# A change to a kernel

A Trainium2 kernel in raw Bass. Each change is traced through the code before it is run; then its result is given, and at the end why.

## The inputs

The reference program's inputs, by name, type and shape:

~~~text
x: float32 [8, 128, 512]
itok_B_3_7: int32 [8]
itok_Bx16_0_63: int32 [8, 16]
itok_B_207_1644: int32 [8]
L0_cond_weight: float32 [8, 512, 512]
L0_attn_wq: float32 [512, 512]
L0_attn_wk: float32 [512, 128]
L0_attn_wv: float32 [512, 128]
L0_attn_wo: float32 [512, 512]
L0_cond2_Wq: float32 [4096, 512]
L0_cond2_Wk: float32 [1024, 512]
L0_cond2_Wv: float32 [1024, 512]
L0_cond2_Wo: float32 [512, 4096]
L0_cond2_q_norm_w: float32 [128]
L0_cond2_k_norm_w: float32 [128]
L0_cond2_k_cache: float32 [64, 32, 8, 128]
L0_cond2_v_cache: float32 [64, 32, 8, 128]
L0_ffn_gate: float32 [8, 16]
L0_ffn_kernel: float32 [512, 512]
L0_ffn_bias: float32 [512]
L0_ffn_lora_A: float32 [16, 32, 512]
L0_ffn_lora_B: float32 [16, 512, 32]
L0_ffn_lora_A_shared: float32 [32, 512]
L0_ffn_lora_B_shared: float32 [512, 32]
~~~

## The kernel

This version passes the check below. Parts that the changes do not touch are left out, as marked.

~~~python
from contextlib import ExitStack
import numpy as np
import concourse.bass as bass
from concourse import mybir
F32 = mybir.dt.float32
R32 = mybir.dt.float32r
BF16 = mybir.dt.bfloat16
I32 = mybir.dt.int32
ALU = mybir.AluOpType
ACT = mybir.ActivationFunctionType
AX = mybir.AxisListType
P = 128
B = 8
D = 512
C = D // P
# ... lines 16 to 20 left out
H2, KV2, HD2 = 32, 8, 128
R2 = H2 // KV2
PAGES, PAGE, PAGES_ROW = 64, 32, 16
CACHED = PAGE * PAGES_ROW
KEYS = CACHED + P
KC = KEYS // P
SCALE2 = 1.0 / float(np.sqrt(HD2))
EPS = 1e-6
QC = R2 * HD2
WC = QC + 2 * HD2
GROUPS = KV2 * B
# ... lines 32 to 37 stand in the diff
MASKED = -1e30
# ... lines 39 to 43 left out
def build_program(nc, I, out):
    ctx = ExitStack()
    with ctx:
        def sb(name, shape, dt=F32, scope=ctx):
# ... lines 48 to 53 stand in the diff
        beff_dram = nc.dram_tensor("beff_dram", [GJ, B, LFLAT], F32, kind="Internal").ap()
        qk_dram = nc.dram_tensor("qk_dram", [2, 2, P, QCOLS + P], F32, kind="Internal").ap()
        bank = [ctx.enter_context(nc.psum_tensor(f"bank{i}", [P, 512], F32)) for i in range(4, 8)]
        pair = [ctx.enter_context(nc.psum_tensor(f"pair{i}", [P, 2, 512], F32)) for i in range(2)]
        b0, b1, b2, b3 = (pair[0][:, 0, :], pair[0][:, 1, :], pair[1][:, 0, :], pair[1][:, 1, :])
        b4, b5, b6, b7 = (t[:, :] for t in bank)
# ... lines 60 to 70 stand in the diff
        lw_h, lw_l = s1("lw_h", [P, C, D], R32), s1("lw_l", [P, C, D], R32)
        wa_h, wa_l = s1("wa_h", [P, C, QKV1], R32), s1("wa_l", [P, C, QKV1], R32)
        wo_h, wo_l = s1("wo_h", [P, R1, D], R32), s1("wo_l", [P, R1, D], R32)
        raw = ExitStack()
# ... lines 75 to 80 left out
        raw = ExitStack()
# ... lines 82 to 91 left out
        qst = [s1(f"qst{k}", [P, R1, PR1 * P], R32) for k in range(2)]
        kbd = [s1(f"kbd{k}", [P, PR1, 2, P], R32) for k in range(2)]
        vp = [s1(f"vp{k}", [P, KV1, 2 * HD1]) for k in range(3)]
        nm1 = [s1(f"nm1_{k}", [P, 4]) for k in range(3)]
        sum1 = [s1(f"sum1_{k}", [P, R1, KV1]) for k in range(2)]
        inv1 = s1("inv1", [P, H1, 1])
        inv_rows = invT[:, :].rearrange("p (h d) -> p h d", h=H1)
# ... lines 99 to 105 stand in the diff
        gate_bd = s1("gate_bd", [P, GJ * B])
# ... lines 107 to 116 left out
        s2 = lambda name, shape, dt=F32: sb(name, shape, dt, ph2)
        wg_h, wg_l, wog_h, wog_l, tabs = [], [], [], [], []
# ... lines 119 to 127 left out
        KT_h, KT_l = s2("KT_h", [P, KEYS], R32), s2("KT_l", [P, KEYS], R32)
        V_h, V_l = s2("V_h", [P, KC - 1, HD2], R32), s2("V_l", [P, KC - 1, HD2], R32)
        VN_h = [s2(f"VN_h{k}", [P, HD2], R32) for k in range(2)]
        VN_l = [s2(f"VN_l{k}", [P, HD2], R32) for k in range(2)]
# ... lines 132 to 148 stand in the diff
        kern_h, kern_l = s3("kern_h", [P, C, D], R32), s3("kern_l", [P, C, D], R32)
# ... lines 150 to 161 left out
        def ev(name):
            if name not in sem_of:
                sem_of[name] = sem(name)
            return sem_of[name]
        def since(e, name, n):
            if n >= 1:
                e.wait_ge(ev(name), n)
        def f32(ap):
            return ap.bitcast(F32)
        def flat(ap):
            return ap.rearrange("p a b -> p (a b)")
# ... lines 173 to 187 left out
        split_in = {i: [] for i in range(GROUPS)}
        for g in range(1, KV2):
            for c in range(C):
                split_in[B * (g - 1) + 1 + c].append((g, c, 0))
                split_in[B * (g - 1) + C + 1 + c].append((g, c, 1))
        def weight_buffers(g, kind):
# ... lines 194 to 199 stand in the diff
            def load_ids():
                e.dma_start(ids[:, :], I["lora_ids"]).then_inc(ev("ld_ids"), 16)
            def load_x_t(b):
                since(e, "x_split", b)
                e.dma_start(xr[:, :, :], I["x_t"][:, :, token_cols(b)]).then_inc(ev("ld_xr"), 16)
# ... lines 205 to 219 left out
            def load_weights1():
                for c in range(C):
                    e.dma_start(w_raw[:, c, :], I["w_qkv1"][:, c, :]).then_inc(ev(f"ld_wa_{c}"), 16)
            def load_lora_factor(m):
                since(e, "pe_leff", m - 1)
# ... lines 225 to 231 stand in the diff
            def store_lora_factor(m):
# ... lines 233 to 244 left out
            def load_x(b):
                since(e, "dv_x1", b - 1)
                e.dma_start(x_in[b % 2][:, :], I["x"][b, :, :]).then_inc(ev(f"ld_x{b % 2}"), 16)
            def store_kT(b):
                since(e, f"ld_qk{b % 2}", 192 * (b // 2))
                e.wait_ge(ev("dv_kT"), b + 1)
                for part, src in enumerate((qkT_h, qkT_l)):
# ... lines 252 to 258 stand in the diff
                        row = 64 * half + HD1 * n
                        src = qk_dram[b % 2, part, :, QCOLS:].rearrange("(r a d) t -> a d r t", a=2, d=HD1)
                        e.dma_start(f32(kbd[b % 2][row:row + HD1, :, half, :]), src[half, :, :, :])\
                            .then_inc(ev(f"ld_qk{b % 2}"), 16)
            def store_qT(b, part):
                e.wait_ge(ev(("ac_qT", "dv_qT")[part]), b + 1)
                e.dma_start(qk_dram[b % 2, part, :, 0:QCOLS], f32((qkT_h, qkT_l)[part][:, 0:QCOLS]))\
                    .then_inc(ev(f"st_qT{part}"), 16)
            def load_qT(b, part):
                e.wait_ge(ev(f"st_qT{part}"), 16 * (b + 1))
                for half in range(2):
                    for n in ((0, 1), (2,))[part]:
                        row = 64 * half + HD1 * n
                        src = qk_dram[b % 2, part, :, 0:QCOLS].rearrange("(a r d) n -> a d r n", a=2, d=HD1)
                        e.dma_start(f32(qst[b % 2][row:row + HD1, :, :]), src[half, :, :, :])\
                            .then_inc(ev(f"ld_qk{b % 2}"), 16)
# ... lines 275 to 281 stand in the diff
                    e.wait_ge(ev("pe_q1"), B)
                if i == 1:
                    phase1_done(e)
# ... lines 285 to 299 stand in the diff
                    e.wait_ge(ev("pe_q1"), B)
                since(e, f"po_wg{kind}", C * g + c)
                e.dma_start((wst, wost)[kind][:, :], (I["w_qkv2"], I["w_o2"])[kind][g, :, c, :])\
                    .then_inc(ev(f"ld_wg{kind}"), 16)
            def load_ffn():
                e.wait_ge(ev("pe_kv"), B * (KV2 - 1))
                e.wait_ge(ev("pe_wo2"), B * (KV2 - 1))
# ... lines 307 to 318 left out
            def load_ffn_b():
# ... lines 320 to 325 left out
                for b in range(B):
                    e.dma_start(b_eff[RANK:2 * RANK, b, :], I["b_shared"]).then_inc(ev("ld_b"), 16)
                    e.dma_start(b_eff[2 * RANK:2 * RANK + 1, b, :], I["bias"]).then_inc(ev("ld_b"), 16)
            def load_x1(b):
                if b == 0:
                    e.wait_ge(ev("dv_k_rope"), 2 * GROUPS)
                since(e, "dv_y", b - 1)
                e.dma_start(x1_in[b % 2][:, :], x1_dram[b, :, :]).then_inc(ev(f"ld_x1_{b % 2}"), 16)
            def store_y(b):
# ... lines 335 to 340 stand in the diff
            load_x_t(1)
# ... lines 342 to 346 left out
            e.dma_start(wo_raw[:, :, :], I["w_o1"]).then_inc(ev("ld_wo"), 16)
            load_kT(0)
            for part in range(2):
                store_qT(0, part)
            load_x_t(2)
# ... lines 352 to 358 stand in the diff
            e.dma_start(kw[:, :], I["k_norm_w"].partition_broadcast(P)).then_inc(ev("ld_small"), 16)
# ... lines 360 to 362 left out
            for n in range(TICKS):
# ... lines 364 to 384 left out
                if n in FACTORS_AT:
                    m = 1 + FACTORS_AT.index(n)
                    store_lora_factor(m)
                    if m == 1:
# ... lines 389 to 394 stand in the diff
                if n == STEPS - 5:
                    load_cache(0)
            phase1_done(e)
            load_cache(1)
# ... lines 399 to 404 stand in the diff
                    for g, c, kind in split_in[i + 1]:
                        load_weight(g, c, kind)
# ... lines 407 to 421 left out
        def pool_program(e):
            done = {"setup": 0, "nr": 0, "tab": 0}
            def link(ins, what):
                done[what] += 1
# ... lines 426 to 444 stand in the diff
                e.wait_ge(ev("po_wo1"), 1)
                e.tensor_tensor(wo_l[:, :, :], wo_raw[:, :, :], f32(wo_h[:, :, :]), ALU.subtract)\
# ... lines 447 to 456 left out
            def inverse_rows(b):
                e.wait_ge(ev("dv_inv1"), b + 1)
                since(e, "dv_on", b)
                e.tensor_copy(inv_rows[:, :, :], inv1[:, :, :].broadcast_to([P, H1, HD1])).then_inc(ev("po_inv"), 1)
            def oT_low(b):
                e.wait_ge(ev("ac_oT"), b + 1)
                since(e, "pe_wo1", b)
# ... lines 464 to 476 stand in the diff
                link(e.tensor_scalar(out=turns, in0=ang, scalar1=float(1 / (2 * np.pi)),
                                     scalar2=MAGIC_ROUND, op0=ALU.mult, op1=ALU.add), "tab")
# ... lines 479 to 484 left out
            def table(n):
# ... lines 486 to 493 left out
                for half in range(2):
                    f = cos if t == 0 else (ang, sin)[half]
                    part = half if t == 0 else 1 - half
                    e.tensor_tensor(tab[:, :, HALF * half:HALF * (half + 1)], f,
                                    w[:, HALF * part:HALF * (part + 1)].unsqueeze(1).broadcast_to([P, B, HALF]),
# ... lines 499 to 505 stand in the diff
                if 0 in steps:
                    e.wait_ge(ev("dv_guess"), 2 * (i + 1))
                for n in steps:
                    e.tensor_tensor(nr_t[:, :], rstd[:, :], rstd[:, :], ALU.mult).then_inc(ev("po_nr"), 1)
                    done["nr"] += 1
                    e.wait_ge(ev("po_nr"), done["nr"])
                    e.tensor_tensor(nr_t[:, :], nr_t[:, :], nr_x[:, :], ALU.mult).then_inc(ev("po_nr"), 1)
# ... lines 513 to 523 left out
                    else:
                        step.then_inc(ev("po_rstd"), 1)
                        e.wait_ge(ev("po_rstd"), 2 * i + 1)
# ... lines 527 to 540 stand in the diff
                    .then_inc(ev("po_norm"), 1)
# ... lines 542 to 553 left out
            for n in range(TICKS):
# ... lines 555 to 567 left out
                    table(b - 2)
# ... lines 569 to 586 stand in the diff
                n = i - FFN_AT
# ... lines 588 to 593 stand in the diff
            for k in range(2):
                e.memset(axT[k][2 * RANK:2 * RANK + 1, :], 1.0).then_inc(ev("po_ones"), 1)
        def vector_program(e):
            done = {"nr": 0}
            def link(ins, what):
                done[what] += 1
# ... lines 600 to 608 stand in the diff
# ... lines 609 to 647 left out
            def kT_low(b):
                since(e, "st_kT", 32 * b)
                e.wait_ge(ev("ac_kT"), b + 1)
                e.tensor_tensor(qkT_l[:, QCOLS:], b1[:, 0:P], f32(qkT_h[:, QCOLS:]), ALU.subtract).then_inc(ev("dv_kT"), 1)
            def qT_low(b):
                since(e, "st_qT1", 16 * b)
                e.wait_ge(ev("ac_qT"), b + 1)
                e.tensor_tensor(qkT_l[:, 0:QCOLS], b1, f32(qkT_h[:, 0:QCOLS]), ALU.subtract).then_inc(ev("dv_qT"), 1)
            def max1(n):
# ... lines 657 to 663 stand in the diff
                    e.tensor_tensor_reduce(out=p1[n % 3][:, j, :], in0=(b4, b5)[n % 2][:, P * j:P * (j + 1)],
# ... lines 665 to 681 left out
            def residual1(b):
# ... lines 683 to 686 left out
                e.tensor_tensor(x1[:, :], b2, x_in[b % 2][:, :], ALU.add).then_inc(ev("dv_x1"), 1)
            def x1T_low(b):
                e.wait_ge(ev("ac_x1T"), b + 1)
# ... lines 690 to 700 stand in the diff
                    .then_inc(ev("dv_vn"), 1)
            def rstd_guess(i):
                e.wait_ge(ev("ac_sq"), 5 * (i + 1))
                since(e, "po_rstd", 2 * i)
                e.tensor_scalar(out=nr_x[:, :], in0=ssq[:, :], scalar1=1.0 / HD2, scalar2=EPS,
                                op0=ALU.mult, op1=ALU.add).then_inc(ev("dv_nr_x"), 1)
# ... lines 707 to 710 left out
                e.tensor_scalar(out=rstd[:, :].bitcast(I32), in0=nr_i[:, :], scalar1=-1.0,
# ... lines 712 to 742 stand in the diff
            def new_kT_low(i):
# ... lines 744 to 753 stand in the diff
# ... lines 754 to 816 left out
            for n in range(TICKS):
# ... lines 818 to 837 left out
                if s == 0 and 0 <= b - 1 < B:
# ... lines 839 to 859 stand in the diff
# ... lines 860 to 868 left out
# ... lines 869 to 893 stand in the diff
                if nxt:
# ... lines 895 to 902 stand in the diff
# ... lines 903 to 907 left out
        def scalar_program(e):
# ... lines 909 to 920 left out
            def hT_high(b):
                since(e, "pe_q1", b)
                e.wait_ge(ev("pe_hT"), b + 1)
                e.activation(flat(hT_h[:, :, :]), b1, ACT.Copy).then_inc(ev("ac_hT"), 1)
            def kv1_out(b):
                k, v = b1[:, 0:KV1 * HD1], b1[:, KV1 * HD1:2 * KV1 * HD1]
                e.wait_ge(ev("pe_kv1"), b + 1)
# ... lines 928 to 934 stand in the diff
                                 v.rearrange("p (q a d) -> p q a d", a=2, d=HD1)[:, :, half, :], ACT.Copy)\
                        .then_inc(ev("ac_kv1"), 1)
            def q1_out(b):
                e.wait_ge(ev("pe_q1"), b + 1)
                since(e, "pe_hT", b + 1)
                e.activation(tok_sb[:, :], b0, ACT.Copy).then_inc(ev("ac_q1"), 1)
# ... lines 941 to 979 left out
            def squares(i):
                since(e, "dv_nr_x", i)
                e.wait_ge(ev("pe_q"), i + 1)
                for h in range(R2):
# ... lines 984 to 997 stand in the diff
                e.activation(QT_h[:, :], b1, ACT.Copy).then_inc(ev("ac_qt"), 1)
            def new_kT_high(i):
# ... lines 1000 to 1005 stand in the diff
                    since(e, "dv_inv2", 4 * i)
                e.activation(prob[:, h, :], prob[:, h, :], ACT.Exp, bias=nm2[:, h:h + 1],
                             scale=-1.0, accum_out=sum2[:, h:h + 1]).then_inc(ev("ac_exp2"), 1)
            def pT2_high(i, c):
                n = KC * i + c
                e.wait_ge(ev("pe_pt"), n + 1)
                since(e, "pe_pv", n - 2)
                e.activation(PT_h[n % 3][:, :], (b6, b7, b2)[n % 3], ACT.Copy).then_inc(ev("ac_pt"), 1)
# ... lines 1014 to 1049 left out
            for n in range(TICKS):
# ... lines 1051 to 1073 left out
                if 0 <= n - STEP_LAG < STEPS and (n - STEP_LAG) % 8 in EVICTED_BY_ACT:
# ... lines 1075 to 1080 stand in the diff
                    cached_kT_high(0)
# ... lines 1082 to 1087 stand in the diff
                exp2(i, 1)
                if prev:
                    o2_high(i - 1)
# ... lines 1091 to 1110 stand in the diff
            for b in range(1, B):
# ... lines 1112 to 1116 left out
        def tensor_program(e):
            def split_mm(o, pairs, part=0, parts=1):
                size = len(pairs) // parts
                for n in range(size * part, size * (part + 1)):
# ... lines 1121 to 1123 left out
                    last = e.matmul(o, al, bh, start=False, stop=(n == len(pairs) - 1))
# ... lines 1125 to 1129 left out
            def lora_factor(m):
# ... lines 1131 to 1134 left out
                for k in range(2):
                    last = e.matmul(b2[64 * k:64 * (k + 1), :], gate_bd[:, :], la[m % 2][:, 512 * k:512 * (k + 1)],
                                    start=True, stop=True)
                last.then_inc(ev("pe_leff"), 1)
            def cond(b, part):
# ... lines 1140 to 1144 left out
                for c in range(2 * part, 2 * part + 2):
# ... lines 1146 to 1149 left out
                    last = e.matmul(b0, xT_l[:, c, cols], lw_h[:, c, :], start=False, stop=(c == C - 1))
                if part == 1:
# ... lines 1152 to 1158 stand in the diff
# ... lines 1159 to 1164 left out
            def q1(b, first, end):
                e.wait_ge(ev("dv_hT"), b + 1)
                e.wait_ge(ev("ac_h"), b + 1)
                for c in range(first, end):
                    e.matmul(b0, hT_h[:, c, :], wa_h[:, c, 0:QCOLS], start=(c == 0), stop=False)
                    e.matmul(b0, hT_h[:, c, :], wa_l[:, c, 0:QCOLS], start=False, stop=False)
                    last = e.matmul(b0, hT_l[:, c, :], wa_h[:, c, 0:QCOLS], start=False, stop=(c == C - 1))
# ... lines 1172 to 1230 left out
            def proj(i, part):
# ... lines 1232 to 1241 left out
                if part < 2:
                    for c in range(2 * part, 2 * part + 2):
                        e.matmul(b4, xT_h[:, c, cols], wg_h[w][:, c, 0:QC], start=(c == 0), stop=False)
                        e.matmul(b4, xT_h[:, c, cols], wg_l[w][:, c, 0:QC], start=False, stop=False)
                        last = e.matmul(b4, xT_l[:, c, cols], wg_h[w][:, c, 0:QC], start=False, stop=(c == C - 1))
                    if part == 1:
                        last.then_inc(ev("pe_q"), 1)
                else:
                    since(e, "dv_o", i - 1)
# ... lines 1251 to 1269 stand in the diff
                last.then_inc(ev("pe_tq"), 1)
            def new_kT(i):
                e.wait_ge(ev("dv_q_rope"), 2 * (i + 1))
                e.wait_ge(ev("ac_sq"), 5 * (i + 1))
                e.wait_ge(ev("dv_k_scale"), i + 1)
                e.transpose(b4[:, 0:P], qk[:, R2, :, :].rearrange("p a d -> p (a d)"), ident[:, :])\
                    .then_inc(ev("pe_tkn"), 1)
# ... lines 1277 to 1283 stand in the diff
                if h >= 2:
                    since(e, "dv_s2", 4 * i + h - 1)
                hc = slice(P * h, P * (h + 1))
                for s in range(2):
# ... lines 1288 to 1293 left out
                    last = e.matmul(o, QT_l[:, hc], KT_h[:, ks2], start=False, stop=True)
# ... lines 1295 to 1390 left out
            for n in range(TICKS):
# ... lines 1392 to 1426 left out
                if n == STEPS:
                    proj(0, 0)
# ... lines 1429 to 1435 stand in the diff
            phase1_done(e)
            for i in range(GROUPS):
                nxt, prev = i + 1 < GROUPS, i > 0
# ... lines 1439 to 1443 left out
                scores2(i, 3)
# ... lines 1445 to 1451 stand in the diff
                p2T(i, 0)
# ... lines 1453 to 1462 stand in the diff
                pv(i, 2)
# ... lines 1464 to 1486 left out
def kernel(**inputs):
# ... lines 1488 to 1498 left out
    w_v = a["L0_cond2_Wv"].reshape(KV2, HD2, D)
# ... lines 1500 to 1511 stand in the diff
        "w_o1": chunks(wo1),
        "w_qkv2": w_qkv2,
# ... lines 1514 to 1520 stand in the diff
        "a_shared": chunks(a["L0_ffn_lora_A_shared"].T),
# ... lines 1522 to 1528 left out
    I = {k: nc.dram_tensor(f"in_{k}", v.shape, mybir.dt.from_np(v.dtype), kind="ExternalInput").ap()
# ... lines 1530 to 1534 left out
~~~

## The check

Each version is built for the chip and then run in the instruction-level simulator with its race detector on. The run must end, and the outputs must be finite and agree with the reference within bounds. A version can fail by a data race, a semaphore race, a deadlock, NaN or inf, wrong values, a read of memory that it has not written, or a refusal by the build. The simulator fills memory that was never written with NaN and refuses most reads of bytes that still belong to an earlier tile. The race detector takes semaphore waits and drains, with what follows from them, as order. Queue order serves between TensorE's matmuls and transposes, except in the row-tile case below; on another engine it does not order a compute instruction's write after an earlier compute instruction's read, whatever the distance. It also counts as data races, when nothing orders them, two engines on one PSUM bank and 32-partition quadrant, reads included; two matmuls from different row tiles of one tiling mode into one bank and quadrant; and two Pool instructions in which different Q7 cores both read or both write the same 16 partitions, the cores being counted from each operand's start partition. A wait on an engine's compute instruction covers its earlier compute instructions. Most reads of SBUF or PSUM bytes last written under another tensor's name are refused, padding included.

## Change 1, to the kernel above

~~~diff
--- before.py
+++ after.py
@@ -32,6 +32,9 @@
 HALF = HD2 // 2
 PR1 = KV1 // 2
 QCOLS = H1 * HD1
+PIECES = C
+PIECE = HD2 * PAGE // C
+PIECES1 = 6
 N_LORA, RANK = 16, 32
 GJ = 8
 LFLAT = D * RANK // GJ
@@ -48,6 +51,7 @@
             return scope.enter_context(nc.sbuf_tensor(name, shape, dt))
         def sem(name):
             return ctx.enter_context(nc.semaphore(name))
+        rows_dram = nc.dram_tensor("rows_dram", [KV2, B * PAGES_ROW, HD2 * PAGE], F32, kind="Internal").ap()
         x1_dram = nc.dram_tensor("x1_dram", [B, P, D], F32, kind="Internal").ap()
         tabs_dram = nc.dram_tensor("tabs_dram", [B, P, 4 * HD2], F32, kind="Internal").ap()
         aeff_dram = nc.dram_tensor("aeff_dram", [GJ, B, LFLAT], F32, kind="Internal").ap()
@@ -60,11 +64,13 @@
         xT_h = sb("xT_h", [P, C, B * P], R32)
         xT_l = sb("xT_l", [P, C, B * P], R32)
         ident = sb("ident", [P, P])
-        lens = sb("lens", [P, B])
-        page_ids = sb("page_ids", [1, B * PAGES_ROW], I32)
+        page_col = sb("page_col", [B * PAGES_ROW, 1], I32)
+        page_ids = sb("page_ids", [B, PAGES_ROW], I32)
         key_mask = sb("key_mask", [P, B, KEYS], BF16)
         acc2 = sb("acc2", [P, B, D])
-        kv = [sb(f"kv{k}", [P, CACHED // P, 2 * HD2]) for k in range(2)]
+        kv = [sb(f"kv{k}", [P, 2, CACHED]) for k in range(2)]
+        kT_in = [t[:, 0, :] for t in kv]
+        v_in = [t[:, 1, :].rearrange("p (c d) -> p c d", c=CACHED // P) for t in kv]
         ph1 = ExitStack()
         s1 = lambda name, shape, dt=F32: sb(name, shape, dt, ph1)
         lw_raw = s1("lw_raw", [P, C, D])
@@ -99,7 +105,7 @@
         causal = s1("causal", [P, P])
         ids = s1("ids", [1, B], I32)
         lens_i = s1("lens_i", [P, B], I32)
-        pos = s1("pos", [P, B])
+        lens, pos = s1("lens", [P, B]), s1("pos", [P, B])
         tok_no = s1("tok_no", [P, 1])
         inv_freq = s1("inv_freq", [P, HALF])
         qw, kw = s1("qw", [P, HD2]), s1("kw", [P, HD2])
@@ -132,17 +138,16 @@
         QT_h, QT_l = s2("QT_h", [P, QC], R32), s2("QT_l", [P, QC], R32)
         qk = s2("qk", [P, R2 + 1, 2, HALF])
         qk_sin = s2("qk_sin", [P, R2 + 1, 2, HALF])
-        sq_junk = s2("sq_junk", [P, R2 + 1, HD2])
-        ssq = s2("ssq", [P, R2 + 1])
-        nr_x, nr_t = s2("nr_x", [P, R2 + 1]), s2("nr_t", [P, R2 + 1])
+        sq_junk = s2("sq_junk", [P, R2, HD2])
+        stats = s2("stats", [P, 10, R2 + 1])
+        ssq, nr_x, nr_t, rstd = (stats[:, k, :] for k in range(4))
+        q_nscale = [stats[:, 4 + k, 0:R2] for k in range(2)]
+        nm2, sum2, inv2 = (stats[:, 6 + k, 0:R2] for k in range(3))
         nr_i = s2("nr_i", [P, R2 + 1], I32)
-        rstd = s2("rstd", [P, R2 + 1])
-        q_nscale = [s2(f"q_nscale{k}", [P, R2]) for k in range(2)]
         prob = s2("prob", [P, R2, KEYS])
-        nm2 = s2("nm2", [P, R2])
-        sum2, inv2 = s2("sum2", [P, R2]), s2("inv2", [P, R2])
         PT_h = [s2(f"PT_h{k}", [P, R2 * P], R32) for k in range(3)]
         PT_l = [s2(f"PT_l{k}", [P, R2 * P], R32) for k in range(3)]
+        rows_in = s2("rows_in", [P, PIECE])
         OT_h, OT_l = s2("OT_h", [P, R2 * P], R32), s2("OT_l", [P, R2 * P], R32)
         ph2.close()
         s3 = lambda name, shape, dt=F32: sb(name, shape, dt)
@@ -194,6 +199,10 @@
             w = g % 2
             return ((wst, wg_h[w], wg_l[w]), (wost, wog_h[w], wog_l[w]))[kind]
         FFN_AT = GROUPS - 6
+        def staged(m):
+            return flat(kv[m % 2][:, :, :]) if m < PIECES1 else rows_in[:, :]
+        ZEROED = {"gate": 1, "vp": 4, "kbd, qst": 8}
+        CONSTANT = {"ident 0": 1, "ident": 2, "causal 0": 3, "causal": 4, "iota": 6}
         def sync_program(e):
             lora_regs = [e.alloc_register(f"lora_id{k}") for k in range(B)]
             page_regs = [e.alloc_register(f"page{k}") for k in range(PAGES_ROW)]
@@ -225,7 +234,7 @@
                 src, half = I[("lora_a", "lora_b")[m // 2]], m % 2
                 e.dma_start(la[m % 2], src[:, LH * half:LH * (half + 1)]).then_inc(ev(f"ld_la{m % 2}"), 16)
             def load_gate():
-                e.wait_ge(ev("dv_gate0"), 1)
+                e.wait_ge(ev("dv_zero"), ZEROED["gate"])
                 for j in range(GJ):
                     e.dma_start(gate_bd[N_LORA * j:N_LORA * (j + 1), B * j:B * (j + 1)],
                                 I["gate_t"]).then_inc(ev("ld_gate"), 16)
@@ -252,7 +261,7 @@
                     e.dma_start(qk_dram[b % 2, part, :, QCOLS:], f32(src[:, QCOLS:])).then_inc(ev("st_kT"), 16)
             def load_kT(b):
                 e.wait_ge(ev("st_kT"), 32 * (b + 1))
-                e.wait_ge(ev("dv_zero"), 4)
+                e.wait_ge(ev("dv_zero"), ZEROED["kbd, qst"])
                 since(e, "pe_s1", 8 * (b - 1))
                 for half in range(2):
                     for n, part in enumerate((0, 1, 0)):
@@ -275,7 +284,7 @@
             def load_cache(i):
                 g, b = divmod(i, B)
                 if i == 0:
-                    e.wait_ge(ev("ld_pages"), 16)
+                    e.wait_ge(ev("ld_pages"), 32)
                     e.wait_ge(ev("st_tab"), 64)
                     e.wait_ge(ev("st_leff"), 128)
                     e.wait_ge(ev("pe_leff"), 4)
@@ -285,15 +294,28 @@
                 since(e, "dv_k_rope", 2 * (i - 1))
                 e.dma_start(tabs[i % 2][:, :, :], tabs_dram[b, :, :].rearrange("p (t d) -> p t d", t=4))\
                     .then_inc(ev(f"ld_tabs{i % 2}"), 16)
-                e.load(page_regs, page_ids[0:1, PAGES_ROW * b:PAGES_ROW * (b + 1)])
-                since(e, "pe_tk", i - 1)
+                rows = slice(PAGES_ROW * b, PAGES_ROW * (b + 1))
+                if b == 0:
+                    gathered = max(PIECES * (g + 1), PIECES1)
+                    for k in range(2):
+                        e.wait_ge(ev(f"st_rows{k}"), 16 * (gathered // 2))
+                since(e, "ac_kt", i - 1)
+                since(e, "po_kt", i - 1)
+                e.dma_start(kT_in[i % 2].rearrange("p (k t) -> p k t", t=PAGE),
+                            rows_dram[g, rows, :].rearrange("k (d t) -> d k t", t=PAGE)).then_inc(ev(f"ld_kT{i % 2}"), 16)
                 since(e, "po_vl", i - 1)
+                e.load(page_regs, page_ids[b:b + 1, :])
                 for k in range(PAGES_ROW):
                     page = e.snap(page_regs[k], min_val=0, max_val=PAGES - 1)
                     j, c = k % (P // PAGE), k // (P // PAGE)
-                    e.dma_start(kv[i % 2][PAGE * j:PAGE * (j + 1), c, :],
-                                I["kv_cache"][g, bass.ds(page, 1), :, :].rearrange("a p n -> (a p) n"))\
+                    e.dma_start(v_in[i % 2][PAGE * j:PAGE * (j + 1), c, :],
+                                I["v_cache"][g, bass.ds(page, 1), :, :].rearrange("a p n -> (a p) n"))\
                         .then_inc(ev(f"ld_kv{i % 2}"), 16)
+            def store_rows(m):
+                g, c = divmod(m, PIECES)
+                e.wait_ge(ev(f"ld_rows{m % 2}"), 16 * (m // 2 + 1))
+                e.dma_start(rows_dram[g, :, PIECE * c:PIECE * (c + 1)], staged(m))\
+                    .then_inc(ev(f"st_rows{m % 2}"), 16)
             def load_weight(g, c, kind):
                 if g == 0 and c == 0:
                     e.wait_ge(ev("pe_cond"), B)
@@ -335,6 +357,8 @@
                 e.wait_ge(ev("dv_y"), b + 1)
                 e.dma_start(out[b, :, :], y[b % 2][:, :]).then_inc(ev(f"st_y{b % 2}"), 16)
             load_ids()
+            e.dma_start(page_col[:, :], I["page_ids"]).then_inc(ev("ld_pages"), 16)
+            e.dma_start(page_ids[:, :], I["page_ids"].rearrange("(b k) a -> b (k a)", b=B)).then_inc(ev("ld_pages"), 16)
             load_x_t(0)
             load_lora_weight(0)
             load_weights1()
@@ -352,7 +376,6 @@
             for part in range(2):
                 load_qT(0, part)
             load_lora_weight(2)
-            e.dma_start(page_ids[:, :], I["page_ids"]).then_inc(ev("ld_pages"), 16)
             e.dma_start(lens_i[:, :], I["lens"].partition_broadcast(P)).then_inc(ev("ld_small"), 16)
             e.dma_start(inv_freq[:, :], I["inv_freq"].partition_broadcast(P)).then_inc(ev("ld_small"), 16)
             e.dma_start(qw[:, :], I["q_norm_w"].partition_broadcast(P)).then_inc(ev("ld_small"), 16)
@@ -389,6 +412,8 @@
                         load_lora_factor(3)
                 if s == 7 and 2 <= b < 6:
                     store_table(b - 2)
+                if s == 4 and 0 <= b - 2 < PIECES1:
+                    store_rows(b - 2)
                 k = n - (8 * (B - 2) + 2)
                 if 0 <= k < 2 * C:
                     load_weight(0, k // 2, k % 2)
@@ -399,6 +424,8 @@
             for i in range(GROUPS):
                 if i + 2 < GROUPS:
                     load_cache(i + 2)
+                if i % 2 == 0 and PIECES1 + i // 2 < PIECES * KV2:
+                    store_rows(PIECES1 + i // 2)
                 if i + 1 == GROUPS:
                     load_x1(0)
                 if i + 1 < GROUPS:
@@ -426,19 +453,19 @@
                 ins.then_inc(ev(f"po_{what}"), 1)
                 e.wait_ge(ev(f"po_{what}"), done[what])
             def constants():
-                e.memset(ident[:, :], 0.0).then_inc(ev("po_setup"), 1)
-                e.wait_ge(ev("po_setup"), 1)
+                e.memset(ident[:, :], 0.0).then_inc(ev("po_const"), 1)
+                e.wait_ge(ev("po_const"), CONSTANT["ident 0"])
                 e.affine_select(out=ident[:, :], in_=ident[:, :], compare_op=ALU.not_equal,
-                                fill=1.0, base=0, pattern=[[-1, P]], channel_multiplier=1).then_inc(ev("po_ident"), 1)
-                e.memset(causal[:, :], 0.0).then_inc(ev("po_setup"), 1)
-                e.wait_ge(ev("po_setup"), 2)
+                                fill=1.0, base=0, pattern=[[-1, P]], channel_multiplier=1).then_inc(ev("po_const"), 1)
+                e.memset(causal[:, :], 0.0).then_inc(ev("po_const"), 1)
+                e.wait_ge(ev("po_const"), CONSTANT["causal 0"])
                 e.affine_select(out=causal[:, :], in_=causal[:, :], compare_op=ALU.is_ge, fill=MASKED,
-                                base=0, pattern=[[-1, P]], channel_multiplier=1).then_inc(ev("po_causal"), 1)
+                                base=0, pattern=[[-1, P]], channel_multiplier=1).then_inc(ev("po_const"), 1)
                 e.iota(key_no, pattern=[[1, CACHED]], base=0, channel_multiplier=0,
-                       allow_small_or_imprecise_dtypes=True).then_inc(ev("po_iota"), 1)
+                       allow_small_or_imprecise_dtypes=True).then_inc(ev("po_const"), 1)
                 e.iota(tok_no[:, :], pattern=[[0, 1]], base=0, channel_multiplier=1,
-                       allow_small_or_imprecise_dtypes=True).then_inc(ev("po_iota"), 1)
-                e.memset(key_mask[:, :, CACHED:], 0.0).then_inc(ev("po_mask0"), 1)
+                       allow_small_or_imprecise_dtypes=True).then_inc(ev("po_const"), 1)
+                e.memset(key_mask[:, :, CACHED:], 0.0)
             def split_wo1():
                 e.wait_ge(ev("ld_wo"), 16)
                 e.tensor_copy(wo_h[:, :, :], wo_raw[:, :, :]).then_inc(ev("po_wo1"), 1)
@@ -464,13 +491,13 @@
                 e.tensor_tensor(oT_l[:, :], on[:, :], f32(oT_h[:, :]), ALU.subtract).then_inc(ev("po_oT"), 1)
             def masks():
                 e.wait_ge(ev("ld_small"), 64)
-                e.wait_ge(ev("po_iota"), 2)
+                e.wait_ge(ev("po_const"), CONSTANT["iota"])
                 link(e.tensor_copy(lens[:, :], lens_i[:, :]), "tab")
                 link(e.tensor_scalar(out=pos[:, :], in0=lens[:, :], scalar1=tok_no[:, 0:1], scalar2=None,
                                      op0=ALU.add), "tab")
                 for b in range(B):
                     e.tensor_scalar(out=key_mask[:, b, 0:CACHED], in0=key_no, scalar1=lens[:, b:b + 1],
-                                    scalar2=MASKED, op0=ALU.is_ge, op1=ALU.mult).then_inc(ev("po_mask"), 1)
+                                    scalar2=MASKED, op0=ALU.is_ge, op1=ALU.mult)
             def angles():
                 link(e.tensor_tensor(ang, pos[:, :].unsqueeze(2).broadcast_to([P, B, HALF]),
                                      inv_freq[:, :].unsqueeze(1).broadcast_to([P, B, HALF]), ALU.mult), "tab")
@@ -499,7 +526,7 @@
                                     ALU.mult).then_inc(ev("po_tabn"), 1)
             def split_weight(g, c, kind):
                 raw, hi, lo = weight_buffers(g, kind)
-                e.wait_ge(ev(f"dv_wg{kind}"), C * g + c + 1)
+                e.wait_ge(ev(f"ac_wg{kind}"), C * g + c + 1)
                 since(e, ("pe_kv", "pe_wo2")[kind], B * (g - 1))
                 e.tensor_tensor(lo[:, c, :], raw[:, :], f32(hi[:, c, :]), ALU.subtract).then_inc(ev(f"po_wg{kind}"), 1)
             def newton(i, steps):
@@ -527,14 +554,33 @@
                         since(e, "dv_s2", 4 * (i - 1))
                         e.tensor_scalar(out=q_nscale[i % 2][:, :], in0=rstd[:, 0:R2], scalar1=-SCALE2, scalar2=None,
                                         op0=ALU.mult).then_inc(ev("po_rstd"), 1)
-            def rope(i):
+            def rope_q(i):
                 e.wait_ge(ev("dv_q_rope"), 2 * (i + 1))
+                e.tensor_tensor(qk[:, 0:R2, :, :], qk[:, 0:R2, :, :], qk_sin[:, 0:R2, :, :], ALU.add)\
+                    .then_inc(ev("po_rope"), 1)
+            def rope_k(i):
                 e.wait_ge(ev("dv_k_rope"), 2 * (i + 1))
-                e.tensor_tensor(qk[:, :, :, :], qk[:, :, :, :], qk_sin[:, :, :, :], ALU.add).then_inc(ev("po_rope"), 1)
+                e.tensor_tensor(qk[:, R2, :, :], qk[:, R2, :, :], qk_sin[:, R2, :, :], ALU.add)\
+                    .then_inc(ev("po_rope"), 1)
+            def gather_rows(m):
+                if m == 0:
+                    e.wait_ge(ev("ld_pages"), 32)
+                    e.wait_ge(ev("pe_leff"), 4)
+                since(e, f"st_rows{m % 2}", 16 * (m // 2))
+                if m >= PIECES1:
+                    e.wait_ge(ev(f"st_rows{(m - 1) % 2}"), 16 * ((m - 1) // 2 + 1))
+                e.indirect_dma_start(staged(m), None, I["k_pages"][:, :],
+                                     bass.IndirectOffsetOnAxis(ap=page_col[:, :], axis=0),
+                                     element_offset=m * PAGES * PIECE).then_inc(ev(f"ld_rows{m % 2}"), 16)
             def split_v(i):
-                e.wait_ge(ev("dv_vh"), i + 1)
-                e.tensor_tensor(V_l[:, :, :], kv[i % 2][:, :, HD2:], f32(V_h[:, :, :]), ALU.subtract)\
+                e.wait_ge(ev("ac_vh"), i + 1)
+                e.tensor_tensor(V_l[:, :, :], v_in[i % 2], f32(V_h[:, :, :]), ALU.subtract)\
                     .then_inc(ev("po_vl"), 1)
+            def cached_kT_low(i):
+                e.wait_ge(ev("ac_kt"), i + 1)
+                since(e, "pe_s2", 4 * i)
+                e.tensor_tensor(KT_l[:, 0:CACHED], kT_in[i % 2], f32(KT_h[:, 0:CACHED]), ALU.subtract)\
+                    .then_inc(ev("po_kt"), 1)
             def norm2(i, h):
                 e.wait_ge(ev("dv_inv2"), 4 * i + h + 1)
                 e.tensor_tensor(prob[:, h, :], prob[:, h, :], inv2[:, h:h + 1].broadcast_to([P, KEYS]), ALU.mult)\
@@ -569,18 +615,24 @@
                 k = n - (8 * (B - 2) + 2) - 2
                 if 0 <= k < 2 * C:
                     split_weight(0, k // 2, k % 2)
+                if s == 6 and 0 <= b - 1 < PIECES1:
+                    gather_rows(b - 1)
                 if n == STEPS + 4:
+                    rope_q(0)
                     newton(0, (0,))
-                    rope(0)
+                    rope_k(0)
                     newton(0, (1, 2))
             phase1_done(e)
+            cached_kT_low(0)
             split_v(0)
             for i in range(GROUPS):
                 for h in range(R2):
                     norm2(i, h)
                 if i + 1 < GROUPS:
+                    cached_kT_low(i + 1)
+                    rope_q(i + 1)
                     newton(i + 1, (0,))
-                    rope(i + 1)
+                    rope_k(i + 1)
                     newton(i + 1, (1, 2))
                 for piece in split_in[i]:
                     split_weight(*piece)
@@ -588,6 +640,8 @@
                 if 0 <= n < C:
                     split_ffn_kernel(n)
                     split_ffn_a(n)
+                if i % 2 == 0 and PIECES1 + i // 2 < PIECES * KV2:
+                    gather_rows(PIECES1 + i // 2)
                 if i + 1 < GROUPS:
                     split_v(i + 1)
             e.wait_ge(ev("pe_wo2"), GROUPS)
@@ -600,9 +654,9 @@
                 ins.then_inc(ev(f"dv_{what}"), 1)
                 e.wait_ge(ev(f"dv_{what}"), done[what])
             def zeros():
-                e.memset(gate_bd[:, :], 0.0).then_inc(ev("dv_gate0"), 1)
+                e.memset(gate_bd[:, :], 0.0).then_inc(ev("dv_zero"), 1)
                 for k in range(3):
-                    e.memset(vp[k][:, :, :], 0.0).then_inc(ev("dv_vzero"), 1)
+                    e.memset(vp[k][:, :, :], 0.0).then_inc(ev("dv_zero"), 1)
                 for k in range(2):
                     e.memset(f32(kbd[k][:, :, :, :]), 0.0).then_inc(ev("dv_zero"), 1)
                     e.memset(f32(qst[k][:, :, :]), 0.0).then_inc(ev("dv_zero"), 1)
@@ -657,7 +711,7 @@
                 e.wait_ge(ev("pe_s1"), n + 1)
                 since(e, "pe_t1", n - 2)
                 if n == 0:
-                    e.wait_ge(ev("po_causal"), 1)
+                    e.wait_ge(ev("po_const"), CONSTANT["causal"])
                     e.wait_ge(ev("dv_wa"), C)
                 since(e, "ac_exp1", 4 * (n - 2))
                 for j in range(4):
@@ -690,11 +744,6 @@
                 cols = token_cols(b)
                 e.tensor_tensor(xT_l[:, :, cols], b2.rearrange("p (c t) -> p c t", c=C), f32(xT_h[:, :, cols]),
                                 ALU.subtract).then_inc(ev("dv_x1T"), 1)
-            def split_weight(g, c, kind):
-                raw, hi, lo = weight_buffers(g, kind)
-                e.wait_ge(ev(f"ld_wg{kind}"), 16 * (C * g + c + 1))
-                since(e, ("pe_kv", "pe_wo2")[kind], B * (g - 1))
-                e.tensor_copy(hi[:, c, :], raw[:, :]).then_inc(ev(f"dv_wg{kind}"), 1)
             def new_v_low(i):
                 e.wait_ge(ev("ac_vn"), i + 1)
                 e.tensor_tensor(VN_l[i % 2][:, :], b5[:, HD2:2 * HD2], f32(VN_h[i % 2][:, :]), ALU.subtract)\
@@ -712,31 +761,27 @@
                                 scalar2=float(RSQRT_MAGIC), op0=ALU.mult, op1=ALU.add).then_inc(ev("dv_guess"), 1)
                 e.tensor_scalar(out=nr_x[:, :], in0=nr_x[:, :], scalar1=-0.5, scalar2=None, op0=ALU.mult)\
                     .then_inc(ev("dv_guess"), 1)
-            def rope(i, part):
+            def rope_q(i):
                 q = b4.rearrange("p (h a d) -> p h a d", h=R2, a=2)
+                t = [tabs[i % 2][:, part, :].rearrange("p (o a d) -> p o a d", o=1, a=2).broadcast_to([P, R2, 2, HALF])
+                     for part in range(2)]
+                e.wait_ge(ev("ac_sq"), 5 * i + 4)
+                e.wait_ge(ev(f"ld_tabs{i % 2}"), 16 * (i // 2 + 1))
+                since(e, "pe_tkn", i)
+                e.tensor_tensor(qk[:, 0:R2, :, :], q, t[0], ALU.mult).then_inc(ev("dv_q_rope"), 1)
+                since(e, "po_rope", 2 * i)
+                e.tensor_tensor(qk_sin[:, 0:R2, :, :], q[:, :, ::-1, :], t[1], ALU.mult).then_inc(ev("dv_q_rope"), 1)
+            def rope_k(i):
                 k = b5[:, 0:HD2].rearrange("p (a d) -> p a d", a=2)
-                t = tabs[i % 2]
-                tq = t[:, part, :].rearrange("p (o a d) -> p o a d", o=1, a=2).broadcast_to([P, R2, 2, HALF])
-                tk = t[:, 2 + part, :].rearrange("p (a d) -> p a d", a=2)
-                if part == 0:
-                    e.wait_ge(ev("ac_sq"), 5 * i + 4)
-                    e.wait_ge(ev(f"ld_tabs{i % 2}"), 16 * (i // 2 + 1))
-                    since(e, "pe_tkn", i)
-                    e.tensor_tensor(qk[:, 0:R2, :, :], q, tq, ALU.mult).then_inc(ev("dv_q_rope"), 1)
-                    e.wait_ge(ev("dv_vn"), i + 1)
-                    e.tensor_tensor(qk[:, R2, :, :], k, tk, ALU.mult).then_inc(ev("dv_k_rope"), 1)
-                else:
-                    since(e, "po_rope", i)
-                    e.tensor_tensor(qk_sin[:, 0:R2, :, :], q[:, :, ::-1, :], tq, ALU.mult).then_inc(ev("dv_q_rope"), 1)
-                    e.tensor_tensor(qk_sin[:, R2, :, :], k[:, ::-1, :], tk, ALU.mult).then_inc(ev("dv_k_rope"), 1)
+                t = [tabs[i % 2][:, 2 + part, :].rearrange("p (a d) -> p a d", a=2) for part in range(2)]
+                e.wait_ge(ev("dv_vn"), i + 1)
+                e.tensor_tensor(qk[:, R2, :, :], k, t[0], ALU.mult).then_inc(ev("dv_k_rope"), 1)
+                e.tensor_tensor(qk_sin[:, R2, :, :], k[:, ::-1, :], t[1], ALU.mult).then_inc(ev("dv_k_rope"), 1)
             def scale_k(i):
                 e.wait_ge(ev("po_rstd"), 2 * i + 1)
-                e.wait_ge(ev("po_rope"), i + 1)
+                e.wait_ge(ev("po_rope"), 2 * (i + 1))
                 e.tensor_scalar(out=qk[:, R2, :, :], in0=qk[:, R2, :, :], scalar1=rstd[:, R2:R2 + 1], scalar2=None,
                                 op0=ALU.mult).then_inc(ev("dv_k_scale"), 1)
-            def cached_kT_low(i):
-                e.wait_ge(ev("ac_kt"), i + 1)
-                e.tensor_tensor(KT_l[:, 0:CACHED], b0, f32(KT_h[:, 0:CACHED]), ALU.subtract).then_inc(ev("dv_kt"), 1)
             def q2T_low(i):
                 e.wait_ge(ev("ac_qt"), i + 1)
                 e.tensor_tensor(QT_l[:, :], b1, f32(QT_h[:, :]), ALU.subtract).then_inc(ev("dv_qt"), 1)
@@ -744,10 +789,6 @@
                 e.wait_ge(ev("ac_ktn"), i + 1)
                 e.tensor_tensor(KT_l[:, CACHED:], b4[:, 0:P], f32(KT_h[:, CACHED:]), ALU.subtract)\
                     .then_inc(ev("dv_ktn"), 1)
-            def v_high(i):
-                e.wait_ge(ev(f"ld_kv{i % 2}"), 16 * PAGES_ROW * (i // 2 + 1))
-                since(e, "pe_pv", KC * i - 1)
-                e.tensor_copy(V_h[:, :, :], kv[i % 2][:, :, HD2:]).then_inc(ev("dv_vh"), 1)
             def max2(i, h):
                 b = i % B
                 e.wait_ge(ev("pe_s2"), 4 * i + h + 1)
@@ -839,21 +880,16 @@
                     inverse1(b - 1)
                 if n in FACTORS_AT:
                     lora_factor(1 + FACTORS_AT.index(n))
-                k = n - (8 * (B - 2) + 2) - 2
-                if 0 <= k < 2 * C:
-                    split_weight(0, k // 2, k % 2)
                 if n == STEPS + 4:
+                    rope_q(0)
                     new_v_low(0)
                     rstd_guess(0)
-                    rope(0, 0)
-                    rope(0, 1)
+                    rope_k(0)
                 if n == STEPS + 7:
-                    cached_kT_low(0)
                     q2T_low(0)
                     scale_k(0)
                     new_kT_low(0)
             phase1_done(e)
-            v_high(0)
             for i in range(GROUPS):
                 nxt, prev = i + 1 < GROUPS, i > 0
                 max2(i, 0)
@@ -869,25 +905,22 @@
                 if not nxt:
                     ffn_T_low(0)
                 if nxt:
+                    rope_q(i + 1)
                     new_v_low(i + 1)
                     rstd_guess(i + 1)
-                    rope(i + 1, 0)
-                    rope(i + 1, 1)
+                    rope_k(i + 1)
                 pT2_low(i, 0)
                 pT2_low(i, 1)
-                if nxt:
-                    cached_kT_low(i + 1)
-                for piece in split_in[i]:
-                    split_weight(*piece)
                 n = i - FFN_AT
                 if n == 0:
                     ffn_shared_a()
                 if 0 <= n < C:
                     ffn_kernel_high(n)
                     ffn_a_high(n)
+                if nxt:
+                    q2T_low(i + 1)
                 pT2_low(i, 2)
                 if nxt:
-                    q2T_low(i + 1)
                     scale_k(i + 1)
                 pT2_low(i, 3)
                 pT2_low(i, 4)
@@ -895,8 +928,6 @@
                     new_kT_low(i + 1)
                 if prev:
                     accumulate(i - 1)
-                if nxt:
-                    v_high(i + 1)
             o2_low(GROUPS - 1)
             ffn_T_low(1)
             accumulate(GROUPS - 1)
@@ -928,7 +959,7 @@
                 since(e, "pe_kT", b)
                 e.activation(k_sb[:, :], k, ACT.Copy).then_inc(ev("ac_kv1"), 1)
                 since(e, "pe_pv1", 2 * (b - 2))
-                e.wait_ge(ev("dv_vzero"), 3)
+                e.wait_ge(ev("dv_zero"), ZEROED["vp"])
                 dst = vp[b % 3][:, :, :].rearrange("p (q a) (w d) -> p q a w d", a=2, w=2)
                 for half in range(2):
                     e.activation(dst[:, :, half, half, :],
@@ -984,14 +1015,15 @@
                     e.activation(sq_junk[:, h, :], b4[:, HD2 * h:HD2 * (h + 1)], ACT.Square,
                                  accum_out=ssq[:, h:h + 1]).then_inc(ev("ac_sq"), 1)
                 e.wait_ge(ev("pe_kv"), i + 1)
-                e.activation(sq_junk[:, R2, :], b5[:, 0:HD2], ACT.Square,
+                e.wait_ge(ev("ac_sq"), 5 * i + 1)
+                e.activation(sq_junk[:, 0, :], b5[:, 0:HD2], ACT.Square,
                              accum_out=ssq[:, R2:R2 + 1]).then_inc(ev("ac_sq"), 1)
                 since(e, "pe_pv", KC * (i - 1))
                 e.activation(VN_h[i % 2][:, :], b5[:, HD2:2 * HD2], ACT.Copy).then_inc(ev("ac_vn"), 1)
             def cached_kT_high(i):
-                e.wait_ge(ev("pe_tk"), i + 1)
+                e.wait_ge(ev(f"ld_kT{i % 2}"), 16 * (i // 2 + 1))
                 since(e, "pe_s2", 4 * i)
-                e.activation(KT_h[:, 0:CACHED], b0, ACT.Copy).then_inc(ev("ac_kt"), 1)
+                e.activation(KT_h[:, 0:CACHED], kT_in[i % 2], ACT.Copy).then_inc(ev("ac_kt"), 1)
             def q2T_high(i):
                 since(e, "pe_s2", 4 * i)
                 e.wait_ge(ev("pe_tq"), i + 1)
@@ -1000,6 +1032,15 @@
                 e.wait_ge(ev("pe_tkn"), i + 1)
                 since(e, "pe_s2", 4 * i)
                 e.activation(KT_h[:, CACHED:], b4[:, 0:P], ACT.Copy).then_inc(ev("ac_ktn"), 1)
+            def v_high(i):
+                e.wait_ge(ev(f"ld_kv{i % 2}"), 16 * PAGES_ROW * (i // 2 + 1))
+                since(e, "pe_pv", KC * i - 1)
+                e.activation(V_h[:, :, :], v_in[i % 2], ACT.Copy).then_inc(ev("ac_vh"), 1)
+            def split_weight(g, c, kind):
+                raw, hi, lo = weight_buffers(g, kind)
+                e.wait_ge(ev(f"ld_wg{kind}"), 16 * (C * g + c + 1))
+                since(e, ("pe_kv", "pe_wo2")[kind], B * (g - 1))
+                e.activation(hi[:, c, :], raw[:, :], ACT.Copy).then_inc(ev(f"ac_wg{kind}"), 1)
             def exp2(i, h):
                 e.wait_ge(ev("dv_s2"), 4 * i + h + 1)
                 if h == 0:
@@ -1075,6 +1116,9 @@
                     pT1_out(n - STEP_LAG)
                 if n == 18:
                     sines()
+                k = n - (8 * (B - 2) + 2) - 2
+                if 0 <= k < 2 * C:
+                    split_weight(0, k // 2, k % 2)
                 if n == STEPS + 4:
                     squares(0)
                 if n == STEPS + 7:
@@ -1082,6 +1126,7 @@
                     q2T_high(0)
                     new_kT_high(0)
             phase1_done(e)
+            v_high(0)
             for i in range(GROUPS):
                 nxt, prev = i + 1 < GROUPS, i > 0
                 exp2(i, 0)
@@ -1091,20 +1136,22 @@
                 exp2(i, 2)
                 exp2(i, 3)
                 if nxt:
+                    cached_kT_high(i + 1)
                     squares(i + 1)
                 else:
                     ffn_T_high(0)
                 pT2_high(i, 0)
                 pT2_high(i, 1)
-                if nxt:
-                    cached_kT_high(i + 1)
-                pT2_high(i, 2)
+                for piece in split_in[i]:
+                    split_weight(*piece)
                 if nxt:
                     q2T_high(i + 1)
+                pT2_high(i, 2)
                 pT2_high(i, 3)
                 pT2_high(i, 4)
                 if nxt:
                     new_kT_high(i + 1)
+                    v_high(i + 1)
             o2_high(GROUPS - 1)
             ffn_T_high(1)
             ffn_ax(0)
@@ -1152,7 +1199,7 @@
                     last.then_inc(ev("pe_cond"), 1)
             def h1T(b):
                 e.wait_ge(ev("ac_h"), b + 1)
-                e.wait_ge(ev("po_ident"), 1)
+                e.wait_ge(ev("po_const"), CONSTANT["ident"])
                 since(e, "dv_qT", b)
                 transpose4(b1, tok_sb[:, :]).then_inc(ev("pe_hT"), 1)
             def kv1(b):
@@ -1251,19 +1298,11 @@
                     split_mm(b5[:, 0:2 * HD2],
                              [(xT_h[:, c, cols], xT_l[:, c, cols], wg_h[w][:, c, QC:], wg_l[w][:, c, QC:])
                               for c in range(C)]).then_inc(ev("pe_kv"), 1)
-            def cached_kT(i):
-                if i == 0:
-                    e.wait_ge(ev("ac_q1"), B)
-                e.wait_ge(ev(f"ld_kv{i % 2}"), 16 * PAGES_ROW * (i // 2 + 1))
-                since(e, "dv_s2", 4 * i)
-                for c in range(CACHED // P):
-                    last = e.transpose(b0[:, P * c:P * (c + 1)], kv[i % 2][:, c, 0:HD2], ident[:, :])
-                last.then_inc(ev("pe_tk"), 1)
             def q2T(i):
                 if i == 0:
                     e.wait_ge(ev("dv_qT"), B)
                 since(e, "dv_s2", 4 * i)
-                e.wait_ge(ev("po_rope"), i + 1)
+                e.wait_ge(ev("po_rope"), 2 * i + 1)
                 for h in range(R2):
                     last = e.transpose(b1[:, P * h:P * (h + 1)], qk[:, h, :, :].rearrange("p a d -> p (a d)"),
                                        ident[:, :])
@@ -1277,7 +1316,7 @@
             def scores2(i, h):
                 if h == 0:
                     e.wait_ge(ev("dv_qt"), i + 1)
-                    e.wait_ge(ev("dv_kt"), i + 1)
+                    e.wait_ge(ev("po_kt"), i + 1)
                 if h == 1:
                     since(e, "dv_acc", i - 1)
                     since(e, "dv_pt", KC * i)
@@ -1429,7 +1468,6 @@
                     proj(0, 1)
                 if n == STEPS + 3:
                     proj(0, 2)
-                    cached_kT(0)
                 if n == STEPS + 7:
                     q2T(0)
                     new_kT(0)
@@ -1445,7 +1483,6 @@
                 if nxt:
                     for part in range(3):
                         proj(i + 1, part)
-                    cached_kT(i + 1)
                 else:
                     wo2(i - 1)
                     ffn_T(0)
@@ -1453,10 +1490,10 @@
                 p2T(i, 1)
                 if prev and nxt:
                     wo2(i - 1)
+                if nxt:
+                    q2T(i + 1)
                 p2T(i, 2)
                 pv(i, 0)
-                if nxt:
-                    q2T(i + 1)
                 p2T(i, 3)
                 pv(i, 1)
                 p2T(i, 4)
@@ -1500,12 +1537,11 @@
     w_qkv2 = np.concatenate([w_q, w_k, w_v], axis=1)
     w_qkv2 = w_qkv2.transpose(0, 2, 1).reshape(KV2, C, P, WC).transpose(0, 2, 1, 3)
     w_o2 = a["L0_cond2_Wo"].reshape(D, KV2, R2, HD2).transpose(1, 3, 2, 0)
-    kv_cache = np.concatenate([a["L0_cond2_k_cache"], a["L0_cond2_v_cache"]], axis=-1)
     arrays = {
         "x": a["x"],
         "x_t": chunks(a["x"].reshape(B * P, D).T),
         "lora_ids": a["itok_B_3_7"].reshape(1, B),
-        "page_ids": a["itok_Bx16_0_63"].reshape(1, B * PAGES_ROW),
+        "page_ids": a["itok_Bx16_0_63"].reshape(B * PAGES_ROW, 1),
         "lens": a["itok_B_207_1644"].reshape(B),
         "lora_w": a["L0_cond_weight"].transpose(0, 2, 1).reshape(8, C, P, D).transpose(0, 2, 1, 3),
         "w_qkv1": chunks(np.concatenate([a["L0_attn_wq"], a["L0_attn_wk"], a["L0_attn_wv"]], axis=1)),
@@ -1514,7 +1550,9 @@
         "w_o2": w_o2,
         "q_norm_w": a["L0_cond2_q_norm_w"],
         "k_norm_w": a["L0_cond2_k_norm_w"],
-        "kv_cache": kv_cache.transpose(2, 0, 1, 3),
+        "k_pages": a["L0_cond2_k_cache"].transpose(2, 3, 1, 0).reshape(KV2, C, PIECE, PAGES).transpose(0, 1, 3, 2)
+        .reshape(-1, PIECE),
+        "v_cache": a["L0_cond2_v_cache"].transpose(2, 0, 1, 3),
         "gate_t": a["L0_ffn_gate"].T,
         "lora_a": a["L0_ffn_lora_A"].transpose(0, 2, 1).reshape(N_LORA, GJ, LFLAT).transpose(1, 0, 2).reshape(P, LFLAT),
         "lora_b": a["L0_ffn_lora_B"].transpose(0, 2, 1).reshape(N_LORA, GJ, LFLAT).transpose(1, 0, 2).reshape(P, LFLAT),
~~~

### Trace

1. Hunks in order.
 - Constants: `PIECES` = 4, `PIECE` = 128·32/4 = 1024, `PIECES1` = 6. New DRAM tensor `rows_dram`.
 - SBUF: `page_col` [128,1], `page_ids` [8,16], `kv` reshaped to [P,2,512] with views `kT_in` and `v_in`. `lens` moves to phase 1. `stats` holds nine small rows, `sq_junk` loses a row, `rows_in` [P,1024] is new.
 - `dv_zero` and `po_const` merge several semaphores. `po_mask` and `po_mask0` go.
 - Sync: `load_cache` reads `rows_dram` and `v_cache`; `store_rows` is new; the page loads move to the front.
 - Pool: `gather_rows`, `cached_kT_low`, and rope in two parts.
 - DVE: loses `split_weight`, `v_high` and `cached_kT_low`. ACT gains `v_high` and `split_weight`.
 - PE: loses `cached_kT`; `q2T(i + 1)` moves before `p2T(i, 2)`.
 - Host: `k_pages` and `v_cache` replace `kv_cache`.

2. Merged counts. `zeros()` increments `dv_zero` once for the gate (1), three times for `vp` (4), and four times for `kbd`/`qst` (8). `ZEROED` says 1, 4 and 8. Pool increments `po_const` in six instructions: ident 1 and 2, causal 3 and 4, iotas 5 and 6. `CONSTANT` agrees. The key-mask writes have no increment now; later Pool increments, such as `po_rstd` reached through `scale_k`, cover the later iterations, and for i = 0 `scale_k(0)` on DVE already waits for a later Pool instruction.

3. Layout of K. `transpose(2, 3, 1, 0)` gives [g, d, t, page]; the reshape splits d·32+t into 4 pieces of 1024, and the next transpose gives rows (g·4+c)·64+page. `element_offset=m * PAGES * PIECE` with m = 4g+c picks exactly that block. `page_col` row 16b+k lands on partition 16b+k, and `store_rows` puts it at columns 1024c. The load `"k (d t) -> d k t"` puts key 32k+t of channel d on partition d. V takes page k to partitions 32(k%4), chunk k//4, so key 128c+32j+t is also 32k+t. The two agree.

4. Shapes and space. `flat(kv[...])` is 2·512 = 1024 wide, matching `PIECE`. Phase 2 grows by 4096 B for `rows_in`, less 512 B of `sq_junk`; 512 B of `page_ids` becomes 68 B. The total cannot be formed from printed lines. `stats` rows 0–3, 4–5 and 6–8 are disjoint.

5. Do gathers overwrite a piece in flight? For m = 2, `since(e, "st_rows0", 16)` covers the store of m = 0. For m = 6 into `rows_in`, the waits are `st_rows0` ≥ 48 and `st_rows1` ≥ 48, and Pool is past `phase1_done`. For m = 7 they are `st_rows1` ≥ 48 and `st_rows0` ≥ 64, so piece 6 has left the single buffer. The full counts of 16 mean that the data landed, as the Trainium skill's DMA page says. `gather_rows(0)` waits `pe_leff` ≥ 4, apparently for `la`; its definition and `FACTORS_AT` are left out.

6. Phase 2 schedule on sync. `load_cache(i + 2)` has b = 0 at i = 8g−2 and needs pieces through 4g+3. Stores issued earlier, up to i = 8g−4, reach m = 6+4g−2 = 4g+4. For g = 1 at i = 6: pieces 6, 7 and 8 are issued and 7 is needed. At g = 7, i = 54, piece 31 was stored at i = 50. These waits can be met.

7. Phase 1 schedule on sync, the same question. `load_cache(0)` has g = b = 0, so `gathered = max(4, 6)` = 6, and it waits for `st_rows0` ≥ 48 and `st_rows1` ≥ 48. The second count needs the stores of m = 1, 3 and 5. They are issued by `if s == 4 and 0 <= b - 2 < PIECES1: store_rows(b - 2)`: m = 0 at b = 2, m = 3 at b = 5, m = 5 at b = 7, s = 4. The assignment of b and s is left out. Eight steps per row follow from `since(e, "pe_s1", 8 * (b - 1))`, and `inverse1(b - 1)` at s = 0 fits b, s = n//8, n%8. Then store 5 is at n = 60.

8. When is `load_cache(0)`? `if n == STEPS - 5`. Eight steps for each of eight rows give STEPS = 64, so n = 59, which is b = 7, s = 3. Sync stands there with `st_rows0` able to reach 48 (pieces 0, 2, 4 at n = 20, 36, 52), but `st_rows1` at 32 (pieces 1 and 3, n = 28 and 44). Piece 5 is gathered by Pool at b = 6, s = 6, n = 54, and only a later instruction of the blocked sync queue stores it. Nobody else increments `st_rows1`. Under this numbering the wait never ends.

9. Could another line store piece 5 sooner? The phase 2 call begins at `PIECES1` + 0 = 6, and the prologue has no `store_rows`. Only the unprinted assignments of b, s and STEPS could save it.

10. Remaining PSUM places. `cached_kT` took `ac_q1` ≥ B and `dv_s2` waits with it. `scores2(i, 0)` still waits `dv_qt`, which follows ACT's `ac_qt`, later on ACT than `q1_out(7)`; b0 is therefore ordered. `q2T` keeps `dv_s2` ≥ 4i, and its `po_rope` ≥ 2i+1 matches the q half as the first of two increments.

11. K and V splits. `cached_kT_low(i)` waits `ac_kt` and `pe_s2` ≥ 4i, so KT_l is not overwritten under `scores2(i - 1)`. `load_cache` waits both `ac_kt` and `po_kt`, and `po_vl`, before refilling the same `kv` slot. ACT's `v_high(i + 1)` waits `pe_pv` ≥ 5(i+1)−1, after chunk 3, the last that reads `V_h`. Pool operands there are all SBUF.

12. Squares. The fifth `sq_junk` write reuses row 0 after `ac_sq` ≥ 5i+1, and the next trip's first write follows `dv_nr_x` ≥ i+1. That is ordered.

13. Weighing. The layouts, merged counts and phase 2 waits hold. Step 8 is a self-blocking wait on the sync queue, met on every schedule if tick numbering is plain division by eight, and it comes before phase 2. The forecast is a deadlock; the doubt lies in the unprinted assignments of b, s and STEPS.

Verdict before the run: it deadlocks (chance of passing: 35 in 100).

### Result

The version deadlocked.

~~~text
DeadlockException: Deadlock detected!
simulate(): machine quiescent with 11 timeline(s) still parked — deadlock:
  Core 0: SP waits for an instruction of its own.
  Core 0: SP is stuck at I-452 (DMACopy, kernel.py:304): st_rows1 (Sem142) is 32 and must be >= 48. SP I-567 (DMACopy, kernel.py:317) would add 16, but comes 34 instructions after this wait, on the same engine; 13 more instructions would add to it.
  Core 0: PE is stuck at I-24146 (Matmult, kernel.py:1314): dv_k_scale (Sem221) is 0 and must be >= 1. DVE I-14262 (TensorScalarPtr, kernel.py:783) would add 1, but comes 2 instructions after I-14259, where DVE is stuck; 63 more instructions would add to it.
  Core 0: PL is stuck at I-10339 (EventSemaphore, just before kernel.py:582): dv_x1T (Sem152) is 7 and must be >= 8. DVE I-14271 (TensorTensor, kernel.py:745) would add 1, but comes 7 instructions after I-14259, where DVE is stuck.
  Core 0: DVE is stuck at I-14259 (TensorTensor, kernel.py:787): ac_qt (Sem219) is 0 and must be >= 1. ACT I-19180 (Activation, k
~~~

## Trying a fix

Steps 7 and 8 found it: `load_cache(0)` waits for `st_rows1` >= 48, which is 32 because piece 5 is not stored. SP I-567 adds the missing 16, yet stands 34 instructions behind I-452 on SP itself. The call must follow `store_rows(5)`; delaying it leaves the earlier stores in place.

~~~diff
--- before.py
+++ after.py
@@ -418,5 +418,5 @@
                 if 0 <= k < 2 * C:
                     load_weight(0, k // 2, k % 2)
-                if n == STEPS - 5:
+                if n == STEPS - 4:
                     load_cache(0)
             phase1_done(e)
~~~

The store condition `s == 4` is tested earlier in the tick than the cache call, so with STEPS = 64 piece 5 is issued at n = 60 just before the wait. Pool already stands past its ticks, so its gather is not held up. The first users of the cache and tables come at STEPS + 4 and later. No count or size changes. The risk is a race or wrong value in phase 2, which the deadlock hid. Chance of passing: 77 in 100.

The patched version passed the check.

The pass confirms that a one-tick delay lifts the block and that no phase 2 fault was hidden behind it; the patched version was not run on a chip. It cures the fault, and keeps the threshold and all six early stores. "With STEPS = 64" and n = 60 rest on left-out assignments; the two runs bear out only the order of piece 5's store and the cache load. The printed phase 2 waits need no mending.

## Why change 1 failed

The deciding rule is in the code and the message: an engine's wait cannot be met by a later instruction of its own stream. A chip would hang too; the Trainium skill's page on hangs lists unsatisfiable semaphore waits as a cause. Before the change, `load_cache(0)` read `kv_cache` directly. It already waited for stores of its own queue, by `st_tab` and `st_leff`, but those waits could be met at its tick, as that version passed; the change added a wait for row stores, of which the last comes later in the queue.

The trace in hindsight. Step 8 decided it, and the pass after a delay of one tick bears out its order of piece 5's store and the cache load. The message's 13 further increments fit the odd pieces 7 to 31.

Steps 7 to 9 rested on left-out assignments of b, s and `STEPS`, and said so; the deadlock settled that doubt, since no hidden offset brought piece 5 forward. Step 5's reading of the `pe_leff` wait and step 4's space total also rested on left-out lines; the program did build. The failing run hardly reached what steps 6 and 10 to 12 treat; the patched version ran through phase 2 with those lines unchanged and passed.

To carry over. When one engine's queue both issues stores and waits for their count, list the stores it has issued before each wait and compare them with the exact threshold, above all where a constant such as `max(...)` asks for more pieces than that load reads.
